# Cross-attention and gated feed-forward block with block-quantised feed-forward operands

A Trainium2 kernel in raw Bass, and a series of changes to it. Each change is traced through the code, then its result is given.

The kernel walks 16 groups, each one half of the heads of one batch: two groups before a hardware loop, four per loop trip, two after it, then a `finish`. In each group the tensor engine writes scores for 12 context chunks in two column halves, the scalar engine turns them into `probs` (six rotating buffers), and the tensor engine multiplies them with the context. The softmax sums are split between the vector engine (`acc_v`) and GpSimd (`acc_p`), joined by `add_last`, and summed over rows by a matmul. GpSimd's `add_heads` sums the normalised heads into `y`, except for the last group, whose heads the vector engine adds in `last_heads`. Every engine runs its own queue, and counting semaphores such as `probs_full`, `sum_v`, `sum_p`, `head_done` and the `ring_full`/`ring_free` pairs order the accesses.

## The inputs

The reference program's inputs, by name, type and shape:

~~~text
x: float32 [8, 100, 128]
ctx_512: float32 [8, 1444, 64]
g_xattn: float32 [1]
g_ffn: float32 [1]
L0_xattn_Wq: float32 [128, 1024]
L0_xattn_Wk: float32 [64, 1024]
L0_xattn_Wv: float32 [64, 1024]
L0_xattn_Wo: float32 [1024, 128]
L0_xattn_bo: float32 [128]
L0_ffn_w_gate: float32 [352, 128]
L0_ffn_w_up: float32 [352, 128]
L0_ffn_w_down: float32 [128, 352]
~~~

## The kernel

This version passes the check below. Parts that the changes do not touch are left out, as marked.

~~~python
from contextlib import ExitStack
import concourse.bass as bass
from concourse import mybir
F32 = mybir.dt.float32
F32R = mybir.dt.float32r
I32 = mybir.dt.int32
ALU = mybir.AluOpType
ACT = mybir.ActivationFunctionType
AX = mybir.AxisListType
B, N, D = 8, 100, 128
M, C = 1444, 64
H = 16
INNER = H * C
F = 352
BLOCK = 16
HG = H // 2
ROWS = HG * N
HALF = ROWS // 2
GROUPS = 2 * B
CHUNKS = 12
PFULL = M // CHUNKS
EXTRA = M - PFULL * CHUNKS
CROWS = [PFULL + (c < EXTRA) for c in range(CHUNKS)]
COFF = [sum(CROWS[:c]) for c in range(CHUNKS + 1)]
TILES, TROWS = 7, 116
TSIZE = [min(TROWS, ROWS - t * TROWS) for t in range(TILES)]
MAXC = [0, 482, 964, M]
PROBS = 6
SLOTS = 2 * CHUNKS
SCORE_BANKS, RING_BANKS = 2, 4
SUM_V = [0, 3, 9, 10, 11]
SUM_P = [1, 2, 4, 5, 6, 7, 8]
ADDS_V, ADDS_P = len(SUM_V), len(SUM_P) - 1
LAST_SUM_V, LAST_SUM_P = [0, 3, 6, 9, 10, 11], [1, 2, 4, 5, 7, 8]
assert all(CROWS[c] == CROWS[0] for c in SUM_V[:2] + SUM_P[:2] + LAST_SUM_V[:2] + LAST_SUM_P[:2])
EPS = 1e-5
EXPONENT = 0x7F800000
HALF_BIT = 0x00400000
FT = [128, 128, 96]
WALL = 3 * D + 3 * D + F
LINKS = 9
MAX_SLOTS = {1: 1, 2: 1, 4: 1, 5: 2, 7: 3, 8: 2, 10: 2, 11: 2, 12: 1, 13: 2, 14: 1, 15: 1, 16: 1, 17: 1}
FFN_SLOTS = {2: ('zT', 0), 4: ('gate', 0), 6: ('up', 0), 19: ('hT', 0), 20: ('hT', 1), 22: ('down', 0)}
W_SLOTS = {slot: ("wT", i) for i, slot in enumerate(FFN_SLOTS)}
POST_SLOTS = {6: ('sum', 0), 8: ('proj', 0), 10: ('proj', 1)}
CTX_SLOTS = {14: ('ctx', 0), 15: ('ctx', 1), 18: ('ctx', 2)}
XT_SLOT = 20
MAX_TILES_SLOT = 17
SHIFT_SLOT = 20
LN2_SLOTS = [12, 13, 17]
Z_SLOTS = [19, 19, 20, 21, 21, 21, 22, 22, 22]
SIGMOID_SLOTS = [5, 6]
H_SLOTS = [7, 8, 9, 10, 11, 12, 13, 14, 16]
ADD_LAG, LAST_ADD_SLOT = 3, 0
# ... lines 55 to 73 left out
START = [("wkT", 0), ("wqT", 0), ("xT", 0), ("A", 0), ("ctx", 0), ("q", 0), ("ctx", 1)]
BETWEEN = {1: ('ctx', 2), 4: ('wqT', 1), 7: ('A', 1), 9: ('wvT', 0), 13: ('vo', 0), 14: ('vo', 1), 16: ('vo', 2), 20: ('vo', 3)}
# ... lines 76 to 78 left out
FINISH = [("proj", 0), ("proj", 1), ("sum", 0), ("zT", 0), ("gate", 0), ("up", 0), ("hT", 0), ("hT", 1), ("down", 0)]
# ... lines 80 to 93 left out
RING = number_ring()
RING_PER_LOOP = RING[(6, ("q", 0))] - RING[(2, ("q", 0))]
# ... lines 96 to 101 left out
class Turn:
    def __init__(self, g, p=0):
        self.g, self.p = g, p
    def count(self, per_group, plus):
        return per_group * self.g + plus + (4 * per_group) * self.p
    def batch(self, ahead=0):
        return self.g // 2 + ahead + 2 * self.p
    def parity(self, ahead=0):
        return (self.g // 2 + ahead) % 2
    def fills(self, ahead=0):
        return (self.g // 2 + ahead) // 2 + 1 + self.p
    def ring(self, key):
        i = RING[(self.g, key)]
        assert self.g >= 1 or isinstance(self.p, int)
        return i % RING_BANKS, i // RING_BANKS + 1 + (RING_PER_LOOP // RING_BANKS) * self.p
    def before(self):
        return Turn(self.g - 1, self.p)
def xattn_ffn(nc, x, ctx_in, g_xattn, g_ffn, Wq, Wk, Wv, Wo, bo, w_gate, w_up, w_down, out):
    with ExitStack() as es:
        def sb(name, shape, dt=F32):
            return es.enter_context(nc.sbuf_tensor(name, shape, dt))
        def sem(name):
            return es.enter_context(nc.semaphore(name))
        scores = es.enter_context(nc.psum_tensor("scores", [128, SCORE_BANKS, 512], F32))
        attn = es.enter_context(nc.psum_tensor("attn", [128, 2, 512], F32))
        ring = es.enter_context(nc.psum_tensor("ring", [128, RING_BANKS, 512], F32))
        ident = sb("ident", [128, 128])
        ones = sb("ones", [128, 2])
        minus_half = sb("minus_half", [128, 1])
        eps = sb("eps", [128, 1])
        unused = sb("unused", [128, 2])
        shift_mask = sb("shift_mask", [128, TILES, TROWS])
        tanh_x = sb("tanh_x", [128, 1])
        tanh_f = sb("tanh_f", [128, 1])
        bo_bc = sb("bo_bc", [128, D])
        wq = sb("wq", [128, INNER])
        wk = sb("wk", [C, INNER])
        wv = sb("wv", [C, INNER])
        wo = sb("wo", [128, HG, D])
        wqT = sb("wqT", [128, HG, D])
        wkT = sb("wkT", [128, HG, 2, C])
        wvT = sb("wvT", [128, HG, 2, C])
        a_all = sb("a_all", [128, H, C])
        vo = sb("vo", [128, H, D])
        w_raw = sb("w_raw", [128, WALL])
        w_fp4 = sb("w_fp4", [128, WALL])
        w_abs = sb("w_abs", [128, WALL])
# ... lines 149 to 152 left out
        downT = sb("downT", [128, 3, D])
        ctx_n = sb("ctx_n", [128, 2, CHUNKS, 2, C])
        k_hl = [sb(f"k_hl{i}", [128, M], F32R) for i in range(2)]
        k_h1 = [sb(f"k_h1{i}", [128, M], F32R) for i in range(2)]
# ... lines 157 to 192 left out
        ctx_loaded = [sem(f"ctx_loaded{i}") for i in range(2)]
        consts_set = sem("consts_set")
        consts_v = sem("consts_v")
        gates_set = sem("gates_set")
        ring_full = [sem(f"ring_full{i}") for i in range(RING_BANKS)]
        ring_free = [sem(f"ring_free{i}") for i in range(RING_BANKS)]
        q_hi_done = sem("q_hi_done")
        k_hi_done = sem("k_hi_done")
        ctx_copied = sem("ctx_copied")
        max_done = sem("max_done")
        scores_full = sem("scores_full")
        probs_full = sem("probs_full")
        pv_done = sem("pv_done")
        attn_copied = sem("attn_copied")
        sum_v = sem("sum_v")
        sum_p = sem("sum_p")
        norm_done = sem("norm_done")
        head_done = sem("head_done")
        last_done = [sem(f"last_done{k}") for k in range(2)]
        ln1_stats = sem("ln1_stats")
        ln1_eps = sem("ln1_eps")
        ln1_rstd = sem("ln1_rstd")
        ln1_done = sem("ln1_done")
        res_done = sem("res_done")
        tbo_done = sem("tbo_done")
        ln2_stats = sem("ln2_stats")
        ln2_eps = sem("ln2_eps")
        ln2_rstd = sem("ln2_rstd")
        ln2_done = sem("ln2_done")
        wq4 = sem("wq4")
        zq4 = sem("zq4")
        hq4 = sem("hq4")
        sigmoid_done = sem("sigmoid_done")
        hid_done = sem("hid_done")
        stored = [sem(f"stored{i}") for i in range(2)]
        block = es.enter_context(nc.Block())
        def wait_reads(engine, *uses, own=None):
            last = {}
            for t, key in uses:
                bank, n = t.ring(key)
                if bank != own and (bank not in last or RING[(t.g, key)] > last[bank][0]):
                    last[bank] = (RING[(t.g, key)], n)
            for bank, (_, n) in last.items():
                engine.wait_ge(ring_free[bank], n)
        def chunks_of(g):
            return (LAST_SUM_V, LAST_SUM_P) if g == GROUPS - 1 else (SUM_V, SUM_P)
        def own_adds(t, which):
            own = len(chunks_of(t.g - 1)[which]) - 1
            return t.count((ADDS_V, ADDS_P)[which], own - (ADDS_V, ADDS_P)[which])
        def added(t, c, back=0):
            by_v, by_p = chunks_of(t.g - back)
            own, per, done = (by_v, ADDS_V, sum_v) if c in by_v else (by_p, ADDS_P, sum_p)
            return done, t.count(per, max(own.index(c), 1) - per * back)
        def all_groups(engine, group, finish):
            for g in (0, 1):
                group(Turn(g))
            with engine.Fori(0, (GROUPS - 4) // 4) as p:
                for g in (2, 3, 4, 5):
                    group(Turn(g, p))
            for g in (GROUPS - 2, GROUPS - 1):
                group(Turn(g))
            finish(Turn(GROUPS))
        def fp4(engine, link, src, dst, mag, step, small, rows, links, base):
            n = src.shape[1] // BLOCK
            blocks = lambda a: a.rearrange("p (n k) -> p n k", k=BLOCK)
            scale, inv = small[0:rows, 0, 0:n], small[0:rows, 1, 0:n]
            wide = lambda a: a.rearrange("p (n o) -> p n o", o=1).to_broadcast([rows, n, BLOCK])
            if link > 0:
                engine.wait_ge(links, base + link)
            if link == 0:
                op = engine.tensor_reduce(scale, blocks(src), AX.X, ALU.max, apply_absolute_value=True)
            elif link == 1:
                op = engine.tensor_scalar(scale, scale, 1.0 / 6.0, 1e-12, ALU.mult, ALU.max)
            elif link == 2:
                op = engine.reciprocal(inv, scale)
# ... lines 268 to 280 left out
        def weights_fp4(engine, link):
            if link == 0:
                engine.wait_ge(ffn_in, 80)
            fp4(engine, link, w_raw[:, :], w_fp4[:, :], w_abs[:, :], w_t[:, :], w_small, 128, wq4, 0)
        def swiglu(engine, t, step):
            if step == 0:
                wait_reads(engine, (t, ("gate", 0)))
                engine.tensor_tensor(e_gate[0:N, :], e_gate[0:N, :], ones[0:N, 0:1].to_broadcast([N, F]), ALU.add).then_inc(hid_done, 1)
            elif step == 1:
                wait_reads(engine, (t, ("up", 0)))
                engine.tensor_tensor(hid[0:N, :], gate[0:N, :], up[0:N, :], ALU.mult).then_inc(hid_done, 1)
            else:
                engine.wait_ge(hid_done, 3 * t.batch() - 1)
                engine.wait_ge(sigmoid_done, 2 * t.batch())
                engine.tensor_tensor(hid[0:N, :], hid[0:N, :], e_gate[0:N, :], ALU.mult).then_inc(hid_done, 1)
        @block.sync
        def _(sp):
            def load_ctx(b, par):
                for i in range(2):
                    sp.dma_start(ctx_n[0:PFULL, par, :, i, :], ctx_in[b, 0:PFULL * CHUNKS, :].rearrange("(p c) d -> p c d", c=CHUNKS)).then_inc(ctx_loaded[par], 16)
                    sp.dma_start(ctx_n[PFULL:PFULL + 1, par, 0:EXTRA, i, :], ctx_in[b, PFULL * CHUNKS:M, :].rearrange("(p c) d -> p c d", c=EXTRA)).then_inc(ctx_loaded[par], 16)
            def load_x(b, par):
                sp.dma_start(x_in[0:N, par, :], x[b, :, :]).then_inc(x_loaded[par], 16)
            sp.dma_start(wk[:, :], Wk).then_inc(wk_in, 16)
            sp.dma_start(wq[:, :], Wq).then_inc(wq_in, 16)
            load_x(0, 0)
            load_ctx(0, 0)
            sp.dma_start(tanh_x[:, :], g_xattn.partition_broadcast(128)).then_inc(small_in, 16)
            sp.dma_start(tanh_f[:, :], g_ffn.partition_broadcast(128)).then_inc(small_in, 16)
            sp.dma_start(bo_bc[:, :], bo.partition_broadcast(128)).then_inc(small_in, 16)
            sp.dma_start(wv[:, :], Wv).then_inc(wvo_in, 16)
            sp.dma_start(wo[:, :, :], Wo.rearrange("(j p) n -> p j n", p=128)).then_inc(wvo_in, 16)
            sp.wait_ge(consts_v, 3)
            for i, w in enumerate((w_gate, w_up)):
                at = w_raw[:, i * 3 * D:(i + 1) * 3 * D].rearrange("p (k n) -> p k n", k=3)
                sp.dma_start(at[:, 0:2, :], w[0:256, :].rearrange("(k p) n -> p k n", p=128)).then_inc(ffn_in, 16)
                sp.dma_start(at[0:FT[2], 2, :], w[256:F, :]).then_inc(ffn_in, 16)
            sp.dma_start(w_raw[:, 6 * D:], w_down).then_inc(ffn_in, 16)
            def store(t):
                b, par = t.batch(-1), t.parity(-1)
                wait_reads(sp, (t, ("down", 0)))
                sp.dma_start(out[b, :, :], y_out[0:N, par, :]).then_inc(stored[par], 16)
            def group(t):
                if t.g % 2 == 0 and t.g + 2 < GROUPS:
                    if t.g >= 2:
                        sp.wait_ge(res_done, t.batch())
                        sp.wait_ge(ln1_done, t.batch())
                    load_x(t.batch(1), t.parity(1))
                    if t.g >= 2:
                        sp.wait_ge(pv_done, t.count(12, 0))
                    load_ctx(t.batch(1), t.parity(1))
                if t.g % 2 and t.g >= 3:
                    store(t)
            def finish(t):
                store(t)
                for par in range(2):
                    sp.wait_ge(stored[par], 16 * (B // 2 + 1))
            all_groups(sp, group, finish)
        @block.gpsimd
        def _(pool):
            pool.memset(ident[:, :], 0.0).then_inc(consts_set, 1)
            pool.memset(ones[:, :], 1.0).then_inc(consts_set, 1)
            pool.memset(minus_half[:, :], -0.5).then_inc(consts_set, 1)
            pool.memset(eps[:, :], EPS).then_inc(consts_set, 1)
            pool.wait_ge(consts_set, 4)
            pool.affine_select(out=ident[:, :], in_=ident[:, :], compare_op=ALU.not_equal, fill=1.0, base=0,
                               pattern=[[-1, 128]], channel_multiplier=1).then_inc(consts_set, 1)
            def rstd_of(stat, which, stats_sem, count, eps_sem, rstd_sem, done):
                pool.wait_ge(stats_sem, count)
                pool.tensor_tensor(stat[0:N, 7:8], stat[0:N, 7:8], eps[0:N, :], ALU.add).then_inc(eps_sem, 1)
                pool.wait_ge(eps_sem, done)
                pool.tensor_tensor(rstd[0:N, which:which + 1], stat[0:N, 7:8], minus_half[0:N, :], ALU.pow).then_inc(rstd_sem, 1)
            def add_heads(t, step):
                if step == 0:
                    wait_reads(pool, (t, ("proj", 0)), (t, ("proj", 1)))
                else:
                    pool.wait_ge(head_done, t.count(4, step - 4))
                if step < 3:
                    n = 4 >> step
                    pool.tensor_tensor(head_out[0:N, 0:n, :], head_out[0:N, 0:n, :], head_out[0:N, n:2 * n, :], ALU.add).then_inc(head_done, 1)
                else:
                    par = (t.g - 1) // 2 % 2
                    old = x_res if t.g % 2 else y
                    pool.tensor_tensor(y[0:N, par, :], old[0:N, par, :], head_out[0:N, 0, :], ALU.add).then_inc(head_done, 1)
            def residual(b, par, fills):
                pool.wait_ge(x_loaded[par], 16 * fills)
                pool.tensor_tensor(x_res[0:N, par, :], x_in[0:N, par, :], bo_bc[0:N, :], ALU.add).then_inc(res_done, 1)
            rstd_of(stats[:, 0, :], 0, ln1_stats, 2, ln1_eps, ln1_rstd, 1)
            pool.memset(shift_mask[:, :, :], 0.0).then_inc(consts_set, 1)
            pool.wait_ge(consts_set, 6)
            pool.affine_select(out=shift_mask[:, :, :], in_=shift_mask[:, :, :], compare_op=ALU.not_equal, fill=-1.0,
                               base=-C, pattern=[[-1, TILES], [0, TROWS]], channel_multiplier=1).then_inc(consts_set, 1)
            pool.wait_ge(consts_set, 7)
            for par in range(2):
                pool.memset(k_h1[par][C:C + TILES, :].bitcast(F32), 1.0).then_inc(consts_set, 1)
            pool.wait_ge(consts_set, 9)
            for par in range(2):
                pool.memset(y_out[:, par, :], 0.0).then_inc(stored[par], 16)
            pool.wait_ge(gates_set, 2)
            pool.tensor_tensor(bo_bc[:, :], bo_bc[:, :], tanh_x[:, 0:1].to_broadcast([128, D]), ALU.mult).then_inc(tbo_done, 1)
            pool.wait_ge(tbo_done, 1)
            residual(0, 0, 1)
            def add(t, c):
                own = chunks_of(t.g)[1]
                i, r = own.index(c), CROWS[c]
                pool.wait_ge(probs_full, t.count(SLOTS, 2 * c + 2))
                if i == 1:
                    if t.g >= 2:
                        pool.wait_ge(sum_v, t.count(ADDS_V, -ADDS_V))
                    left = probs[0:r, own[0], :]
                else:
                    pool.wait_ge(sum_p, t.count(ADDS_P, i - 1))
                    left = acc_p[0:r, t.g % 2, :]
                pool.tensor_tensor(acc_p[0:r, t.g % 2, :], left, probs[0:r, c % PROBS, :], ALU.add).then_inc(sum_p, 1)
            def group(t):
                for c in range(CHUNKS):
                    if c == 2 and t.g % 2 == 0 and t.g + 2 < GROUPS:
                        rstd_of(stats[:, 0, :], 0, ln1_stats, 2 * t.batch(2), ln1_eps, ln1_rstd, t.batch(2))
                        residual(t.batch(1), t.parity(1), t.fills(1))
                    if c == 7 and t.g % 2 == 0 and t.g >= 2:
                        rstd_of(stats[:, 1, :], 1, ln2_stats, 2 * t.batch(), ln2_eps, ln2_rstd, t.batch())
                    if t.g % 2 and t.g >= 3 and c in (1, 2, 4):
                        swiglu(pool, t, (1, 2, 4).index(c))
                    if t.g == 0 and c in (4, 9):
                        weights_fp4(pool, 3 if c == 4 else 7)
                    if c == 5 and t.g >= 1:
                        for step in range(4):
                            add_heads(t, step)
                    if c in chunks_of(t.g)[1][1:]:
                        add(t, c)
            def finish(t):
                rstd_of(stats[:, 1, :], 1, ln2_stats, 2 * t.batch(), ln2_eps, ln2_rstd, t.batch())
            all_groups(pool, group, finish)
        @block.scalar
        def _(act):
            def ring_use(t, key):
# ... lines 417 to 467 left out
                elif kind == "proj":
                    if k == 0:
                        wait_reads(act, (t, ("sum", 0)))
                        if t.g >= 2:
                            act.wait_ge(head_done, t.count(4, -4))
                    for i in range(4):
                        h = 4 * k + i
# ... lines 475 to 497 left out
            def copy_attn(t, k):
                act.wait_ge(pv_done, t.count(12, k - 1))
                act.activation(attn_sb[:, k * HALF:(k + 1) * HALF], attn[:, k, 0:HALF], ACT.Copy).then_inc(attn_copied, 1)
            def exps(t, slot):
                c, k = slot // 2, slot % 2
                r = CROWS[c]
                act.wait_ge(scores_full, t.count(SLOTS, slot + 1))
                old = c - PROBS
                if t.g > 0 or old >= 0:
                    back = old < 0
                    act.wait_ge(pv_done, t.count(12, old // 2 * 2 + k + 1))
                    if k == 0:
                        act.wait_ge(*added(t, old % CHUNKS, back))
                act.activation(probs[0:r, c % PROBS, k * HALF:(k + 1) * HALF], scores[0:r, slot % SCORE_BANKS, 0:HALF],
                               ACT.Exp).then_inc(probs_full, 1)
            def group(t):
                for slot in range(SLOTS):
                    exps(t, slot)
                    if t.g >= 1 and slot in (1, 3):
                        copy_attn(t, slot // 2)
                    for key in ring_keys(t.g, slot):
                        ring_use(t, key)
            def finish(t):
                copy_attn(t, 0)
                copy_attn(t, 1)
                for key in FINISH:
                    ring_use(t, key)
            all_groups(act, group, finish)
        @block.tensor
        def _(pe):
            pe.wait_ge(consts_set, 5)
            def ring_use(t, key):
                kind, k = key
# ... lines 531 to 546 left out
                elif kind == "A":
                    wait_reads(pe, (t, ("wqT", k)), (t, ("wkT", 0)), own=bank)
                    for i in range(4):
                        j = 4 * k + i
                        mm = pe.matmul(dst[:, i * 128:(i + 1) * 128], wqT[:, j, :], wkT[:, j, :, :].rearrange("p r c -> p (r c)"), start=True, stop=True)
                elif kind == "vo":
                    wait_reads(pe, (t, ("wvT", 0)), own=bank)
                    r = k % 2
                    for i in range(4):
# ... lines 556 to 566 left out
                elif kind == "q":
                    if t.g % 2:
                        if t.g < 0:
                            wait_reads(pe, (t, ("xT", 0)), (t, ("A", 0)), own=bank)
                        else:
                            wait_reads(pe, (t.before(), ("xT", 0)), own=bank)
                    if t.g == 0:
                        wait_reads(pe, (t.before(), ("A", 1)), own=bank)
                    par = (t.g + 1) // 2 % 2
                    for i in range(HG // 2):
# ... lines 577 to 585 left out
                elif kind == "xT":
                    pe.wait_ge(ln1_done, 1 if t.g < 0 else t.batch(2))
                    mm = pe.transpose(dst[:, 0:N], x_hat[0:N, :], ident[0:N, 0:N])
                elif kind == "max":
                    tile, part = k // 3, k % 3
                    if k in (0, 9):
                        pe.wait_ge(q_hi_done, t.count(4, 6 + 2 * (k > 0)))
                    if t.g < 0 and k < 3:
                        wait_reads(pe, (t, ("ctx", k)), own=bank)
                    if t.g > 0 and t.g % 2 and k == 0:
                        wait_reads(pe, *[(t.before(), ("ctx", used)) for used in range(3)], own=bank)
                    par = (t.g + 1) // 2 % 2
                    rows, a, b = TSIZE[tile], MAXC[part], MAXC[part + 1]
                    mm = pe.matmul(dst[0:rows, 0:b - a], q_hh[:, (t.g + 1) % 2, tile * TROWS:tile * TROWS + rows], k_hl[par][:, a:b], start=True, stop=True)
                elif kind == "shift":
                    pe.wait_ge(max_done, t.count(1, 2))
                    mm = pe.matmul(dst[C:C + TILES, 0:TROWS], maxes[0:TROWS, :], ident[0:TROWS, 0:TROWS], start=True, stop=True)
                elif kind == "sum":
                    pe.wait_ge(sum_v, own_adds(t, 0) + 1)
                    for h in range(HG):
                        mm = pe.matmul(dst[0:N, h:h + 1], acc_v[0:CROWS[0], (t.g + 1) % 2, h * N:(h + 1) * N], ones[0:CROWS[0], 0:1], start=True, stop=True)
                elif kind == "proj":
                    pe.wait_ge(attn_copied, t.count(2, k - 1))
                    if k == 0 and t.g == 1:
                        wait_reads(pe, *[(Turn(-1), ("vo", part)) for part in range(4)], own=bank)
                    for i in range(4):
                        h = 4 * k + i
                        mm = pe.matmul(dst[0:N, i * D:(i + 1) * D], attn_sb[:, h * N:(h + 1) * N], vo[:, HG * ((t.g + 1) % 2) + 2 * i + k, :], start=True, stop=True)
                elif kind == "zT":
                    pe.wait_ge(zq4, LINKS * t.batch())
                    mm = pe.transpose(dst[:, 0:N], z_fp4[0:N, :], ident[0:N, 0:N])
                elif kind in ("gate", "up"):
                    wait_reads(pe, (t, ("zT", 0)), own=bank)
                    mm = pe.matmul(dst[0:N, 0:F], zT[:, :], (gateT if kind == "gate" else upT)[:, :], start=True, stop=True)
                elif kind == "hT":
                    pe.wait_ge(hq4, LINKS * t.batch())
                    for i in (0, 1) if k == 0 else (2,):
                        mm = pe.transpose(dst[0:FT[i], (i % 2) * N:(i % 2 + 1) * N], h_fp4[0:N, 128 * i:128 * i + FT[i]], ident[0:N, 0:N])
                elif kind == "down":
                    wait_reads(pe, (t, ("hT", 0)), (t, ("hT", 1)), own=bank)
                    for i in range(3):
                        mm = pe.matmul(dst[0:N, 0:D], hT[0:FT[i], i, :], downT[0:FT[i], i, :], start=(i == 0), stop=(i == 2))
# ... lines 628 to 630 left out
            def score_slot(t, slot):
                c, k = slot // 2, slot % 2
                par, half, r, a = t.parity(), t.g % 2, CROWS[c], COFF[c]
                if t.g > 0 or slot >= SCORE_BANKS:
                    pe.wait_ge(probs_full, t.count(SLOTS, slot + 1 - SCORE_BANKS))
                if slot == 0:
                    wait_reads(pe, *[(t.before(), key) for key in (("q", 0), ("shift", 0))])
                    if t.g == 0:
                        pe.wait_ge(ctx_copied, 1)
                        pe.wait_ge(consts_set, 9)
                cols = slice(k * HALF, (k + 1) * HALF)
                dst = scores[0:r, slot % SCORE_BANKS, 0:HALF]
                pe.matmul(dst, k_hl[par][:, a:a + r], q_hh[:, half, cols], start=True, stop=False)
                pe.matmul(dst, k_h1[par][0:C + TILES, a:a + r], q_ls[0:C + TILES, half, cols], start=False, stop=True).then_inc(scores_full, 1)
            def attn_pair(t, i, back):
                j, k = i // 2, i % 2
                par = (t.g - back) // 2 % 2
                pe.wait_ge(probs_full, t.count(SLOTS, 4 * j + 3 + k - SLOTS * back))
                if j == 0 and t.g >= 1:
                    pe.wait_ge(attn_copied, t.count(2, k - 1))
                for i in (1, 0):
                    c = 2 * j + i
                    r = CROWS[c]
                    mm = pe.matmul(attn[64 * i:64 * i + C, k, 0:HALF], ctx_n[0:r, par, c, 0, :], probs[0:r, c % PROBS, k * HALF:(k + 1) * HALF],
                                   start=(j == 0), stop=(j == CHUNKS // 2 - 1))
                mm.then_inc(pv_done, 1)
            def group(t):
                for slot in range(SLOTS):
                    score_slot(t, slot)
                    for key in ring_keys(t.g, slot):
                        ring_use(t, key)
                    if slot % 2 == 0:
                        i = slot // 2 - 2
                        if i >= 0:
                            attn_pair(t, i, 0)
                        elif t.g >= 1:
                            attn_pair(t, i + CHUNKS, 1)
            def finish(t):
                for i in (CHUNKS - 2, CHUNKS - 1):
                    attn_pair(t, i, 1)
                for key in FINISH:
                    ring_use(t, key)
            all_groups(pe, group, finish)
        @block.vector
        def _(dve):
            w3 = w_raw[:, 0:6 * D].rearrange("p (w k n) -> p w k n", w=2, k=3)
            dve.memset(unused[:, :], 0.0).then_inc(consts_v, 1)
            dve.memset(wkT[:, :, :, :], 0.0).then_inc(consts_v, 1)
            dve.memset(w3[FT[2]:128, :, 2, :], 0.0).then_inc(consts_v, 1)
            dve.memset(max3[:, TILES - 1, :], 0.0).then_inc(consts_v, 1)
            def z_fp4_link(t, link):
                if link == 0:
                    dve.wait_ge(ln2_done, t.batch())
                fp4(dve, link, z[0:N, :], z_fp4[0:N, :], f_abs[0:N, 0:D], f_t[0:N, 0:D], f_small, N, zq4, LINKS * t.batch(-1))
            def h_fp4_link(t, link):
                if link == 0:
                    dve.wait_ge(hid_done, 3 * t.batch())
                fp4(dve, link, hid[0:N, :], h_fp4[0:N, :], f_abs[0:N, :], f_t[0:N, :], f_small, N, hq4, LINKS * t.batch(-1))
            def last_heads(t):
                par = t.parity(-1)
                wait_reads(dve, (t, ("sum", 0)))
                for i in range(4):
                    for k in range(2):
                        bank, n = t.ring(("proj", k))
                        h = 4 * k + i
                        if i == 0:
                            dve.wait_ge(ring_full[bank], n)
                        else:
                            dve.wait_ge(last_done[k], i)
                        part = ring[0:N, bank, i * D:(i + 1) * D]
                        if i == 0 and k == 1:
                            op = dve.tensor_scalar(head_out[0:N, 0, :], part, rsum[0:N, h:h + 1], None, ALU.mult)
                        else:
                            chain = (y[0:N, par, :], head_out[0:N, 0, :])[k]
                            op = dve.scalar_tensor_tensor(out=chain, in0=part, scalar=rsum[0:N, h:h + 1], in1=chain, op0=ALU.mult, op1=ALU.add)
                        op.then_inc(last_done[k] if i < 3 else ring_free[bank], 1)
                wait_reads(dve, (t, ("proj", 0)), (t, ("proj", 1)))
                dve.tensor_tensor(y[0:N, par, :], y[0:N, par, :], head_out[0:N, 0, :], ALU.add).then_inc(head_done, 4)
            def sigmoid(t, half):
                if half == 0:
                    dve.wait_ge(hid_done, 3 * t.batch() - 2)
                cols = slice(half * F // 2, (half + 1) * F // 2)
                dve.reciprocal(e_gate[0:N, cols], e_gate[0:N, cols]).then_inc(sigmoid_done, 1)
            def ln_stats(step, src, stat, done, before):
                if step == 0:
                    dve.bn_stats(stat[0:N, 0:6], src).then_inc(done, 1)
                else:
                    dve.wait_ge(done, before + 1)
                    dve.memset(unused[0:1, 0:1], 0.0)
                    dve.bn_aggr(stat[0:N, 6:8], stat[0:N, 0:6]).then_inc(done, 1)
            def ln_apply(src, dst, stat, which, done):
                dve.tensor_scalar(dst, src, stat[0:N, 6:7], rstd[0:N, which:which + 1], ALU.subtract, ALU.mult).then_inc(done, 1)
            def ring_use(t, key):
                kind, k = key
# ... lines 725 to 731 left out
                elif kind == "q":
                    half = (t.g + 1) % 2
                    for r in range(2):
                        rows, cols = slice(64 * r, 64 * r + C), slice(r * HALF, (r + 1) * HALF)
                        dve.wait_ge(q_hi_done, t.count(4, 4 + 2 * r + 2))
                        op = dve.tensor_tensor(q_ls[0:C, half, cols], src[rows, 0:HALF], q_hh[rows, half, cols].bitcast(F32), ALU.subtract)
                    op.then_inc(free, 1)
# ... lines 739 to 743 left out
                elif kind == "max":
                    tile, part = k // 3, k % 3
                    rows = TSIZE[tile]
                    dve.tensor_reduce(max3[0:rows, tile, part:part + 1], src[0:rows, 0:MAXC[part + 1] - MAXC[part]], AX.X, ALU.max).then_inc(free, 1)
                elif kind == "shift":
                    dve.tensor_tensor(q_ls[C:C + TILES, (t.g + 1) % 2, :].rearrange("p (k n) -> p k n", k=TILES), shift_mask[C:C + TILES, :, :],
                                      src[C:C + TILES, 0:TROWS].rearrange("p (o n) -> p o n", o=1).to_broadcast([TILES, TILES, TROWS]), ALU.mult).then_inc(free, 1)
                elif kind == "sum":
                    dve.reciprocal(rsum[0:N, :], src[0:N, 0:HG]).then_inc(norm_done, 1)
                    dve.wait_ge(norm_done, t.count(1, 0))
                    dve.tensor_scalar(rsum[0:N, :], rsum[0:N, :], tanh_x[0:N, :], None, ALU.mult).then_inc(free, 1)
                elif kind == "down":
                    par = t.parity(-1)
                    dve.wait_ge(stored[par], 16 * t.fills(-1))
                    dve.scalar_tensor_tensor(out=y_out[0:N, par, :], in0=src[0:N, 0:D], scalar=tanh_f[0:N, :], in1=y[0:N, par, :],
                                             op0=ALU.mult, op1=ALU.add).then_inc(free, 1)
            def add(t, c):
                i, r = chunks_of(t.g)[0].index(c), CROWS[c]
                dve.wait_ge(probs_full, t.count(SLOTS, 2 * c + 2))
                if i == 1:
                    left = probs[0:r, SUM_V[0], :]
                else:
                    dve.wait_ge(sum_v, t.count(ADDS_V, i - 1))
                    left = acc_v[0:r, t.g % 2, :]
                dve.tensor_tensor(acc_v[0:r, t.g % 2, :], left, probs[0:r, c % PROBS, :], ALU.add).then_inc(sum_v, 1)
            def add_last(t):
                r, par = CROWS[0], (t.g + 1) % 2
                dve.wait_ge(sum_p, own_adds(t, 1))
                dve.wait_ge(sum_v, own_adds(t, 0))
                dve.tensor_tensor(acc_v[0:r, par, :], acc_v[0:r, par, :], acc_p[0:r, par, :], ALU.add).then_inc(sum_v, 1)
            def max_tiles(t):
                wait_reads(dve, (t, ("max", 19)), (t, ("max", 20)))
                dve.tensor_reduce(maxes[0:TROWS, :], max3[0:TROWS, :, :], AX.X, ALU.max).then_inc(max_done, 1)
            def ln1(t, step):
                par = t.parity(1)
                if step < 2:
                    if step == 0:
                        dve.wait_ge(x_loaded[par], 16 * t.fills(1))
                    ln_stats(step, x_in[0:N, par, :], stats[:, 0, :], ln1_stats, 2 * t.batch(1))
                else:
                    dve.wait_ge(ln1_rstd, t.batch(2))
                    ln_apply(x_in[0:N, par, :], x_hat[0:N, :], stats[:, 0, :], 0, ln1_done)
            def ln2(t, step):
                b = t.batch(-1)
                par = t.parity(-1)
                if step < 2:
                    if step == 0:
                        dve.wait_ge(head_done, t.count(4, 0))
                    ln_stats(step, y[0:N, par, :], stats[:, 1, :], ln2_stats, 2 * b)
                else:
                    dve.wait_ge(ln2_rstd, t.batch())
                    ln_apply(y[0:N, par, :], z[0:N, :], stats[:, 1, :], 1, ln2_done)
# ... lines 796 to 801 left out
            for key in START:
                if key[0] == "shift":
                    max_tiles(Turn(-1))
                    dve.wait_ge(consts_set, 7)
                ring_use(Turn(-1), key)
            dve.wait_ge(gates_set, 2)
            def group(t):
                even = t.g % 2 == 0
                for slot in range(SLOTS):
                    for key in ring_keys(t.g, slot):
                        ring_use(t, key)
                    if slot == MAX_TILES_SLOT and t.g + 1 < GROUPS:
                        max_tiles(t)
                    c = (slot - ADD_LAG) // 2
                    if (slot - ADD_LAG) % 2 == 0 and c in chunks_of(t.g)[0][1:]:
                        add(t, c)
                    if t.g >= 1 and slot == LAST_ADD_SLOT:
                        add(t.before(), CHUNKS - 1)
                    if t.g >= 1 and slot == LAST_ADD_SLOT + 1:
                        add_last(t)
                    if even and t.g + 2 < GROUPS and slot in (1, 2, 8):
                        ln1(t, (1, 2, 8).index(slot))
                    if even and t.g >= 2:
                        if slot in LN2_SLOTS:
                            ln2(t, LN2_SLOTS.index(slot))
                        for link in [i for i in range(LINKS) if Z_SLOTS[i] == slot]:
                            z_fp4_link(t, link)
                    if not even and t.g >= 3:
                        if slot in SIGMOID_SLOTS:
                            sigmoid(t, SIGMOID_SLOTS.index(slot))
                        if slot in H_SLOTS:
                            h_fp4_link(t, H_SLOTS.index(slot))
                    if t.g == 0 and slot in (3, 4, 5, 11, 12, 14, 22):
                        weights_fp4(dve, {3: 0, 4: 1, 5: 2, 11: 4, 12: 5, 14: 6, 22: 8}[slot])
# ... lines 836 to 858 left out
_INS = ["x", "ctx_512", "g_xattn", "g_ffn", "L0_xattn_Wq", "L0_xattn_Wk", "L0_xattn_Wv", "L0_xattn_Wo", "L0_xattn_bo",
        "L0_ffn_w_gate", "L0_ffn_w_up", "L0_ffn_w_down"]
def kernel(**inputs):
# ... lines 862 to 866 left out
    for name in _INS:
        a = np.ascontiguousarray(inputs[name])
        arrays[f"in_{name}"] = a
        args.append(nc.dram_tensor(f"in_{name}", a.shape, mybir.dt.from_np(a.dtype), kind="ExternalInput").ap())
    args.append(nc.dram_tensor("out", (B, N, D), F32, kind="ExternalOutput").ap())
# ... lines 872 to 875 left out
~~~

## The check

Each version is built for the chip and then run in the instruction-level simulator with its race detector on. The run must end, and the outputs must be finite and agree with the reference within bounds. A version can fail by a data race (a PSUM bank conflict among them), a semaphore race, a deadlock, NaN or inf, wrong values, a read of memory that it has not written, or a refusal by the build. The simulator fills memory that was never written with NaN and refuses most reads of bytes that still belong to an earlier tile.

## Change 1, to the kernel above

~~~diff
--- before.py
+++ after.py
@@ -30,9 +30,10 @@
 SCORE_BANKS, RING_BANKS = 2, 4
 SUM_V = [0, 3, 9, 10, 11]
 SUM_P = [1, 2, 4, 5, 6, 7, 8]
-ADDS_V, ADDS_P = len(SUM_V), len(SUM_P) - 1
-LAST_SUM_V, LAST_SUM_P = [0, 3, 6, 9, 10, 11], [1, 2, 4, 5, 7, 8]
+ADDS_V, ADDS_P = len(SUM_V), 1
+LAST_SUM_V, LAST_SUM_P = [0, 3, 6, 8, 9, 10, 11], [1, 2, 4, 5, 7]
 assert all(CROWS[c] == CROWS[0] for c in SUM_V[:2] + SUM_P[:2] + LAST_SUM_V[:2] + LAST_SUM_P[:2])
+DMA_ADDS = len(SUM_P) - 2
 EPS = 1e-5
 EXPONENT = 0x7F800000
 HALF_BIT = 0x00400000
@@ -206,6 +207,7 @@
         attn_copied = sem("attn_copied")
         sum_v = sem("sum_v")
         sum_p = sem("sum_p")
+        sum_d = sem("sum_d")
         norm_done = sem("norm_done")
         head_done = sem("head_done")
         last_done = [sem(f"last_done{k}") for k in range(2)]
@@ -236,13 +238,17 @@
                 engine.wait_ge(ring_free[bank], n)
         def chunks_of(g):
             return (LAST_SUM_V, LAST_SUM_P) if g == GROUPS - 1 else (SUM_V, SUM_P)
-        def own_adds(t, which):
-            own = len(chunks_of(t.g - 1)[which]) - 1
-            return t.count((ADDS_V, ADDS_P)[which], own - (ADDS_V, ADDS_P)[which])
+        def own_adds(t):
+            return t.count(ADDS_V, len(chunks_of(t.g - 1)[0]) - 1 - ADDS_V)
+        def dma_adds(t, n, back=0):
+            return t.count(16 * DMA_ADDS, 16 * (n - DMA_ADDS * back))
         def added(t, c, back=0):
             by_v, by_p = chunks_of(t.g - back)
-            own, per, done = (by_v, ADDS_V, sum_v) if c in by_v else (by_p, ADDS_P, sum_p)
-            return done, t.count(per, max(own.index(c), 1) - per * back)
+            if c in by_v:
+                return sum_v, t.count(ADDS_V, max(by_v.index(c), 1) - ADDS_V * back)
+            if c in by_p[:2]:
+                return sum_p, t.count(ADDS_P, 1 - ADDS_P * back)
+            return sum_d, dma_adds(t, by_p.index(c) - 1, back)
         def all_groups(engine, group, finish):
             for g in (0, 1):
                 group(Turn(g))
@@ -387,11 +393,15 @@
                 if i == 1:
                     if t.g >= 2:
                         pool.wait_ge(sum_v, t.count(ADDS_V, -ADDS_V))
-                    left = probs[0:r, own[0], :]
+                    pool.tensor_tensor(acc_p[0:r, t.g % 2, :], probs[0:r, own[0], :], probs[0:r, c % PROBS, :], ALU.add).then_inc(sum_p, 1)
                 else:
-                    pool.wait_ge(sum_p, t.count(ADDS_P, i - 1))
-                    left = acc_p[0:r, t.g % 2, :]
-                pool.tensor_tensor(acc_p[0:r, t.g % 2, :], left, probs[0:r, c % PROBS, :], ALU.add).then_inc(sum_p, 1)
+                    if i == 2:
+                        pool.wait_ge(sum_p, t.count(ADDS_P, 1))
+                        if t.g >= 1:
+                            pool.wait_ge(sum_d, dma_adds(t, 0))
+                    else:
+                        pool.wait_ge(sum_d, dma_adds(t, i - 2))
+                    pool.dma_start(acc_p[0:r, t.g % 2, :], probs[0:r, c % PROBS, :], accum_op=ALU.add).then_inc(sum_d, 16)
             def group(t):
                 for c in range(CHUNKS):
                     if c == 2 and t.g % 2 == 0 and t.g + 2 < GROUPS:
@@ -601,7 +611,7 @@
                     pe.wait_ge(max_done, t.count(1, 2))
                     mm = pe.matmul(dst[C:C + TILES, 0:TROWS], maxes[0:TROWS, :], ident[0:TROWS, 0:TROWS], start=True, stop=True)
                 elif kind == "sum":
-                    pe.wait_ge(sum_v, own_adds(t, 0) + 1)
+                    pe.wait_ge(sum_v, own_adds(t) + 1)
                     for h in range(HG):
                         mm = pe.matmul(dst[0:N, h:h + 1], acc_v[0:CROWS[0], (t.g + 1) % 2, h * N:(h + 1) * N], ones[0:CROWS[0], 0:1], start=True, stop=True)
                 elif kind == "proj":
@@ -768,8 +778,8 @@
                 dve.tensor_tensor(acc_v[0:r, t.g % 2, :], left, probs[0:r, c % PROBS, :], ALU.add).then_inc(sum_v, 1)
             def add_last(t):
                 r, par = CROWS[0], (t.g + 1) % 2
-                dve.wait_ge(sum_p, own_adds(t, 1))
-                dve.wait_ge(sum_v, own_adds(t, 0))
+                dve.wait_ge(sum_d, dma_adds(t, len(chunks_of(t.g - 1)[1]) - 2, 1))
+                dve.wait_ge(sum_v, own_adds(t))
                 dve.tensor_tensor(acc_v[0:r, par, :], acc_v[0:r, par, :], acc_p[0:r, par, :], ALU.add).then_inc(sum_v, 1)
             def max_tiles(t):
                 wait_reads(dve, (t, ("max", 19)), (t, ("max", 20)))
~~~

The change keeps the first add into `acc_p` on the GpSimd engine, turns the later ones into accumulating DMAs counted on `sum_d`, and moves chunk 8 of the last group to the vector engine. Two things are to be checked: whether each accumulating DMA into `acc_p` starts only after the preceding add has landed, and whether `last_heads` touches `y` and `head_out` only after `add_heads` has finished with them.

Group g raises `sum_p` once, in the branch `i == 1`. At `i == 2` Pool waits for `sum_p` at g + 1 and, from group 1 on, for `sum_d` at 80g, since `DMA_ADDS` is 5. At larger `i` it waits for 80g + 16(i - 2), the full 16 of every earlier DMA. Each DMA therefore starts after the preceding add has landed.

In group 15, step 3 of `add_heads` writes `y[0:N, 1, :]` and raises `head_done` to 60. It runs at `c == 5`, after chunk 2's `sum_p` increment. Behind it, until `finish`, stand only the DMAs of chunks 5 and 7, and neither waits for 60. By the Trainium skill's "GPSIMD Engine Reference", a Pool instruction does not hold back the next one, and two Q7 cores generate the descriptors. So `sum_d` at 1248 in `add_last` does not cover the other cores' rows of `y`.

`last_heads`, with `t.g` 16 and `par` 1, waits for ring counts that step 3 does not raise, then reads `y[0:N, par, :]`. That read races with step 3. `head_out` has the same gap at `k == 1`, one operation later.

Verdict: it fails with a data race.

Result: the version failed with a data race.

~~~text
RaceCondition: Single-core race (core 0)
READ(y) without proper synchronization with prior op WRITE(y) which is Pool instruction #230, but this READ is only synchronized with Pool instructions through #229.
Prior Instruction I-643 :  PL TensorTensor wait:S[head_done]>=59 out=[dt.float32@y_set+128:[[256, 100], [1, 128]]] in=[dt.float32@x_res_set+128:[[256, 100], [1, 128]], dt.float32@head_out_set:[[1024, 100], [1, 128]]] op=AluOpType.add  update:S[head_done]++1
[cut]
~~~

## Change 2, to the kernel above

~~~diff
--- before.py
+++ after.py
@@ -30,9 +30,10 @@
 SCORE_BANKS, RING_BANKS = 2, 4
 SUM_V = [0, 3, 9, 10, 11]
 SUM_P = [1, 2, 4, 5, 6, 7, 8]
-ADDS_V, ADDS_P = len(SUM_V), len(SUM_P) - 1
-LAST_SUM_V, LAST_SUM_P = [0, 3, 6, 9, 10, 11], [1, 2, 4, 5, 7, 8]
+ADDS_V, ADDS_P = len(SUM_V), 1
+LAST_SUM_V, LAST_SUM_P = [0, 3, 6, 8, 9, 10, 11], [1, 2, 4, 5, 7]
 assert all(CROWS[c] == CROWS[0] for c in SUM_V[:2] + SUM_P[:2] + LAST_SUM_V[:2] + LAST_SUM_P[:2])
+DMA_ADDS = len(SUM_P) - 2
 EPS = 1e-5
 EXPONENT = 0x7F800000
 HALF_BIT = 0x00400000
@@ -206,6 +207,7 @@
         attn_copied = sem("attn_copied")
         sum_v = sem("sum_v")
         sum_p = sem("sum_p")
+        sum_d = sem("sum_d")
         norm_done = sem("norm_done")
         head_done = sem("head_done")
         last_done = [sem(f"last_done{k}") for k in range(2)]
@@ -236,13 +238,17 @@
                 engine.wait_ge(ring_free[bank], n)
         def chunks_of(g):
             return (LAST_SUM_V, LAST_SUM_P) if g == GROUPS - 1 else (SUM_V, SUM_P)
-        def own_adds(t, which):
-            own = len(chunks_of(t.g - 1)[which]) - 1
-            return t.count((ADDS_V, ADDS_P)[which], own - (ADDS_V, ADDS_P)[which])
+        def own_adds(t):
+            return t.count(ADDS_V, len(chunks_of(t.g - 1)[0]) - 1 - ADDS_V)
+        def dma_adds(t, n, back=0):
+            return t.count(16 * DMA_ADDS, 16 * (n - DMA_ADDS * back))
         def added(t, c, back=0):
             by_v, by_p = chunks_of(t.g - back)
-            own, per, done = (by_v, ADDS_V, sum_v) if c in by_v else (by_p, ADDS_P, sum_p)
-            return done, t.count(per, max(own.index(c), 1) - per * back)
+            if c in by_v:
+                return sum_v, t.count(ADDS_V, max(by_v.index(c), 1) - ADDS_V * back)
+            if c in by_p[:2]:
+                return sum_p, t.count(ADDS_P, 1 - ADDS_P * back)
+            return sum_d, dma_adds(t, by_p.index(c) - 1, back)
         def all_groups(engine, group, finish):
             for g in (0, 1):
                 group(Turn(g))
@@ -387,11 +393,15 @@
                 if i == 1:
                     if t.g >= 2:
                         pool.wait_ge(sum_v, t.count(ADDS_V, -ADDS_V))
-                    left = probs[0:r, own[0], :]
+                    pool.tensor_tensor(acc_p[0:r, t.g % 2, :], probs[0:r, own[0], :], probs[0:r, c % PROBS, :], ALU.add).then_inc(sum_p, 1)
                 else:
-                    pool.wait_ge(sum_p, t.count(ADDS_P, i - 1))
-                    left = acc_p[0:r, t.g % 2, :]
-                pool.tensor_tensor(acc_p[0:r, t.g % 2, :], left, probs[0:r, c % PROBS, :], ALU.add).then_inc(sum_p, 1)
+                    if i == 2:
+                        pool.wait_ge(sum_p, t.count(ADDS_P, 1))
+                        if t.g >= 1:
+                            pool.wait_ge(sum_d, dma_adds(t, 0))
+                    else:
+                        pool.wait_ge(sum_d, dma_adds(t, i - 2))
+                    pool.dma_start(acc_p[0:r, t.g % 2, :], probs[0:r, c % PROBS, :], accum_op=ALU.add).then_inc(sum_d, 16)
             def group(t):
                 for c in range(CHUNKS):
                     if c == 2 and t.g % 2 == 0 and t.g + 2 < GROUPS:
@@ -601,7 +611,7 @@
                     pe.wait_ge(max_done, t.count(1, 2))
                     mm = pe.matmul(dst[C:C + TILES, 0:TROWS], maxes[0:TROWS, :], ident[0:TROWS, 0:TROWS], start=True, stop=True)
                 elif kind == "sum":
-                    pe.wait_ge(sum_v, own_adds(t, 0) + 1)
+                    pe.wait_ge(sum_v, own_adds(t) + 1)
                     for h in range(HG):
                         mm = pe.matmul(dst[0:N, h:h + 1], acc_v[0:CROWS[0], (t.g + 1) % 2, h * N:(h + 1) * N], ones[0:CROWS[0], 0:1], start=True, stop=True)
                 elif kind == "proj":
@@ -689,6 +699,7 @@
             def last_heads(t):
                 par = t.parity(-1)
                 wait_reads(dve, (t, ("sum", 0)))
+                dve.wait_ge(head_done, t.count(4, -4))
                 for i in range(4):
                     for k in range(2):
                         bank, n = t.ring(("proj", k))
@@ -768,8 +779,8 @@
                 dve.tensor_tensor(acc_v[0:r, t.g % 2, :], left, probs[0:r, c % PROBS, :], ALU.add).then_inc(sum_v, 1)
             def add_last(t):
                 r, par = CROWS[0], (t.g + 1) % 2
-                dve.wait_ge(sum_p, own_adds(t, 1))
-                dve.wait_ge(sum_v, own_adds(t, 0))
+                dve.wait_ge(sum_d, dma_adds(t, len(chunks_of(t.g - 1)[1]) - 2, 1))
+                dve.wait_ge(sum_v, own_adds(t))
                 dve.tensor_tensor(acc_v[0:r, par, :], acc_v[0:r, par, :], acc_p[0:r, par, :], ALU.add).then_inc(sum_v, 1)
             def max_tiles(t):
                 wait_reads(dve, (t, ("max", 19)), (t, ("max", 20)))
~~~

The change turns all but the first `acc_p` add of each group into accumulating DMAs counted on `sum_d`, and gives `last_heads` a wait on `head_done`. Two things are to be checked: whether every reader or rewriter of `acc_p` and `probs` waits for the `sum_d` count of the DMA concerned, and whether the `head_done` count in `last_heads` covers the last `add_heads` writes.

With `DMA_ADDS` 5, the DMA at index `i` of `SUM_P` brings `sum_d` to 80g + 16(i - 1), and its successor waits for that value, so one of these DMAs is in flight at a time. `exps` rewrites a `probs` slot after `added`: chunk 4, index 2, gives 80g + 16; chunk 8 of the previous group, index 6, gives 80g + 16(5 - 5), that group's last DMA. `add_last` reads `acc_p` after 80g, and for the last group after 1280 - 32 = 1248, which is 15 × 80 + 3 × 16. The half of `acc_p` is rewritten two groups later, after `sum_v` at 5(g - 1): four own adds and one `add_last` per group through g - 2. Each access waits for its DMA.

`add_heads` raises `head_done` four times per group from group 1, so step 3 of group 15 brings 60. `last_heads` runs with `t.g` 16 and waits for `t.count(4, -4)`, 64 - 4 = 60. That increment is attached to the instruction that writes `y` and reads `head_out`, so both are finished before the vector engine touches them.

Verdict: it passes the check.

Result: the version passed the check.

## Change 3, on top of change 2

~~~diff
--- before.py
+++ after.py
@@ -401,6 +401,7 @@
                             pool.wait_ge(sum_d, dma_adds(t, 0))
                     else:
                         pool.wait_ge(sum_d, dma_adds(t, i - 2))
+                    pool.wait_ge(consts_set, 5)
                     pool.dma_start(acc_p[0:r, t.g % 2, :], probs[0:r, c % PROBS, :], accum_op=ALU.add).then_inc(sum_d, 16)
             def group(t):
                 for c in range(CHUNKS):
@@ -699,7 +700,6 @@
             def last_heads(t):
                 par = t.parity(-1)
                 wait_reads(dve, (t, ("sum", 0)))
-                dve.wait_ge(head_done, t.count(4, -4))
                 for i in range(4):
                     for k in range(2):
                         bank, n = t.ring(("proj", k))
~~~

The change adds a wait for `consts_set` to reach 5 before each accumulating DMA and removes the `head_done` wait from `last_heads`. Two things are to be checked: whether the remaining waits order the last `add_heads` accesses to `y` and `head_out` before `last_heads` uses them, and whether `consts_set` has reached 5 wherever the new wait stands.

Step 3 of `add_heads` in group 15 reads `head_out[0:N, 0, :]`, writes `y[0:N, 1, :]` and brings `head_done` to 60. The deleted line was the wait for that 60. What remains in `finish` ahead of `last_heads` is chunk 11's `add`, with `probs_full` at 384 and `sum_v` at 80, `add_last`, with `sum_d` at 1248 and `sum_v` at 81, `norm_done` at 16, and the ring counts. `sum_p` gets its increment at chunk 2, before `add_heads` runs at `c == 5`. The DMAs of chunks 5 and 7 are issued behind step 3 on waits for `probs_full`, `sum_d` and `consts_set`, none of which step 3 raises.

The Trainium skill's "GPSIMD Engine Reference" says that a Pool instruction's completion gates only what waits on its semaphore. A later DMA's count thus does not show that step 3 has landed. The first `scalar_tensor_tensor` of `last_heads` reads `y[0:N, par, :]`, `par` 1, with nothing after step 3 to order it.

`consts_set` gets four memset increments and a fifth from `affine_select`, and Pool waits for 9 before any group. The new wait always finds at least 5 and says nothing about `y`. The read races with the write.

Verdict: it fails with a data race.

Result: the version failed with a data race.

~~~text
RaceCondition: Single-core race (core 0)
READ(y) without proper synchronization with prior op WRITE(y) which is Pool instruction #230, but this READ is only synchronized with Pool instructions through #229.
Prior Instruction I-679 :  PL TensorTensor wait:S[head_done]>=59 out=[dt.float32@y_set+128:[[256, 100], [1, 128]]] in=[dt.float32@x_res_set+128:[[256, 100], [1, 128]], dt.float32@head_out_set:[[1024, 100], [1, 128]]] op=AluOpType.add  update:S[head_done]++1
[cut]
~~~
